# A change to a kernel

A Trainium2 kernel in raw Bass. Each change is traced through the code before it is run; then its result is given, and at the end why.

## The inputs

From the reference program:

~~~python
kernel_name = 'mk_gnn_preln_d1_gnn_r32_a22cc9'
_drawn_inputs = setup_inputs
def setup_inputs(seed: int=0):
    np.random.seed(seed)
    _w = jnp.asarray
    def _rec_inputs():
        import jax
        import jax.numpy as jnp
        _gk = jax.random.key(seed)
        x = -0.000202 + 1 * jax.random.normal(jax.random.fold_in(_gk, 1), (50000, 128), jnp.float32)
        src = jax.random.randint(jax.random.fold_in(_gk, 2), (25000,), 0, 50000, jnp.int32)
        dst = jnp.minimum((50000 * jax.random.uniform(jax.random.fold_in(_gk, 3), (25000,)) ** 2.0).astype(jnp.int32), 49999)
        _o = jnp.argsort(dst, stable=True)
        src = src[_o]
        dst = dst[_o]
        edge_weight = jax.random.uniform(jax.random.fold_in(_gk, 12), (25000,), jnp.float32, 0.0, 0.999998)
        return (x, src, dst, edge_weight)
    x, src, dst, edge_weight = _rec_inputs()
    def _L0_gnn_setup():
        import jax, jax.numpy as jnp
        import numpy as np
        N, E, H = (50000, 25000, 128)
        LN_EPS = 1e-05
        def layer_norm(x, gamma, beta):
            mu = jnp.mean(x, axis=-1, keepdims=True)
            var = jnp.mean((x - mu) ** 2, axis=-1, keepdims=True)
            return (x - mu) * jax.lax.rsqrt(var + LN_EPS) * gamma + beta
        key = jax.random.key(seed)
        ks = jax.random.split(key, 8)
        sc = 1.0 / np.sqrt(2 * H)
        return {'x': jax.random.normal(ks[0], (N, H), dtype=jnp.float32), 'edge_index': jax.random.randint(ks[1], (2, E), 0, N, dtype=jnp.int64), 'edge_weights': jax.random.uniform(ks[2], (E,), dtype=jnp.float32), 'msg_w': jax.random.normal(ks[3], (2 * H, H), dtype=jnp.float32) * sc, 'msg_b': jnp.zeros((H,), jnp.float32), 'msg_g': jnp.ones((H,), jnp.float32), 'msg_beta': jnp.zeros((H,), jnp.float32), 'upd_w': jax.random.normal(ks[4], (2 * H, H), dtype=jnp.float32) * sc, 'upd_b': jnp.zeros((H,), jnp.float32), 'upd_g': jnp.ones((H,), jnp.float32), 'upd_beta': jnp.zeros((H,), jnp.float32), 'gate_w': jax.random.normal(ks[5], (H, 1), dtype=jnp.float32) / np.sqrt(H), 'gate_b': jnp.zeros((1,), jnp.float32)}
    _L0_gnn_all = _L0_gnn_setup()
    _L0_gnn_in = {k: v for k, v in _L0_gnn_all.items() if k in ('msg_w', 'msg_b', 'msg_g', 'msg_beta', 'upd_w', 'upd_b', 'upd_g', 'upd_beta', 'gate_w', 'gate_b')}
    del _L0_gnn_all
    return {'x': x, 'src': src, 'dst': dst, 'edge_weight': edge_weight, 'L0_gnn_msg_w': _L0_gnn_in['msg_w'], 'L0_gnn_msg_b': _L0_gnn_in['msg_b'], 'L0_gnn_msg_g': _L0_gnn_in['msg_g'], 'L0_gnn_msg_beta': _L0_gnn_in['msg_beta'], 'L0_gnn_upd_w': _L0_gnn_in['upd_w'], 'L0_gnn_upd_b': _L0_gnn_in['upd_b'], 'L0_gnn_upd_g': _L0_gnn_in['upd_g'], 'L0_gnn_upd_beta': _L0_gnn_in['upd_beta'], 'L0_gnn_gate_w': _L0_gnn_in['gate_w'], 'L0_gnn_gate_b': _L0_gnn_in['gate_b']}
def setup_inputs(seed=0):
    import zlib
    import numpy as np
    out = dict(_drawn_inputs(seed))
    spreads = {'L0_gnn_msg_b': (0.0, 0.659),
     'L0_gnn_msg_g': (1.0, 0.6),
     'L0_gnn_msg_beta': (0.0, 0.8),
     'L0_gnn_upd_b': (0.0, 0.1),
     'L0_gnn_upd_g': (1.0, 0.2),
     'L0_gnn_upd_beta': (0.0, 0.276)}
    factors = {}
    for name, (base, spread) in spreads.items():
        noise = np.random.default_rng([zlib.crc32(name.encode()), seed]).standard_normal(out[name].shape)
        drawn = base * np.exp(spread * noise) if base else spread * noise
        out[name] = jnp.asarray(drawn.astype(out[name].dtype))
    for name, factor in factors.items():
        out[name] = (out[name] * factor).astype(out[name].dtype)
    return out
~~~

## The kernel

This version passes the check below. Parts that the changes do not touch are left out, as marked.

~~~python
from contextlib import ExitStack
import concourse.bass as bass
from concourse import mybir
N, E, H = 50000, 25000, 128
P = 128
G = 4
NG = -(-N // (P * G))
LAST_BASE = N - P * G
J = 196
EG = J // G
EPAD = P * J
FULL = E // J
REST = E - FULL * J
RING = 30
EPS = 1e-5
FAR = float(1 << 20)
NO_NODE = 1 << 17
XS = 8
BORDERS1, VIOLATIONS, FLAG, BORDERS2, MATRICES, INDICES, WEIGHTS = 3, 7, 8, 10, 14, 26, 34
f32, bf16, i32 = mybir.dt.float32, mybir.dt.bfloat16, mybir.dt.int32
u32, u8 = mybir.dt.uint32, mybir.dt.uint8
ALU, ACT, AX = mybir.AluOpType, mybir.ActivationFunctionType, mybir.AxisListType
class Group:
    def __init__(self, at, turn=None, un=0):
        self.at, self.turn, self.un = at, turn, un
    def back(self, k):
        return Group(self.at - k, self.turn, self.un)
    def times(self, c, d=0):
        return c * self.at + d if self.turn is None else self.turn * (c * self.un) + (c * self.at + d)
    def rounds(self, c, d=0, ring=4):
        a = c * (self.at // ring) + d
        return a if self.turn is None else self.turn * (c * self.un // ring) + a
class Steps:
    def __init__(self, sem, per):
        self.sem, self.per, self.eng, self.g, self.n = sem, per, None, None, 0
    def begin(self, eng, g):
        self.eng, self.g, self.n = eng, g, 0
    def mark(self, ins):
        self.n += 1
        assert self.n <= self.per
        ins.then_inc(self.sem, 1)
    def wait(self):
        self.eng.wait_ge(self.sem, self.g.times(self.per, self.n))
    def after(self, eng, g, n=None):
        eng.wait_ge(self.sem, g.times(self.per, self.per if n is None else n))
def run_steps(eng, step, n_groups, skew, lead, un):
    turns = (n_groups - 1 - lead) // un
    stop = lead + turns * un
    for s in range(lead):
        step(Group(s))
    with eng.Fori(0, turns) as i:
        for u in range(un):
            step(Group(lead + u, i, un))
    for s in range(stop, n_groups + skew):
        step(Group(s))
def live(g, n_groups):
    return g.turn is not None or 0 <= g.at < n_groups
def beyond(g, n):
    return g.turn is not None or g.at >= n
def build(nc, x, src, dst, edge_weight, msg_w, msg_b, msg_g, msg_beta, upd_w, upd_b, upd_g, upd_beta,
# ... lines 61 to 63 left out
    with ctx:
        def sb(name, shape, dt=f32):
            return ctx.enter_context(nc.sbuf_tensor(name, shape, dt))
        def sem(name):
            return ctx.enter_context(nc.semaphore(name))
        def sem4(name):
            return [sem(f"{name}{i}") for i in range(4)]
        sums_dram = nc.dram_tensor("running_sums", (EPAD, H), f32).ap()
        sorted_dram = nc.dram_tensor("sorted_edges", (EPAD, 4), i32).ap()
        ring = sb("ring", [P, RING * 2 * G * H])
        work = sb("work", [P, 14 * G * H])
        o = work[:, 0:4 * G * H].rearrange("p (a k h) -> p a k h", a=4, h=H)
        t_buf = work[:, 4 * G * H:8 * G * H].rearrange("p (a k h) -> p a k h", a=4, h=H)
        ht_dst = work[:, 8 * G * H:12 * G * H].rearrange("p (a f) -> p a f", a=4)
        ht_src = work[:, 12 * G * H:14 * G * H].rearrange("p (a f) -> p a f", a=2)
        hrow = sb("hrow", [P, 4, G, H])
        acc = sb("acc", [P, 4, G, H])
        at_ = sb("at", [P, 2, G * H])
        xload = sb("xload", [P, XS, G, H])
        junk = sb("junk", [P, 2, G, H], bf16)
        w_all = sb("w_all", [P, 4, H])
        w_u1 = sb("w_u1", [P, H + 1])
        w_ug = sb("w_ug", [P, H])
        g_msg = sb("g_msg", [P, H])
        be_msg = sb("be_msg", [P, H])
        g_upd = sb("g_upd", [P, H])
        be_upd = sb("be_upd", [P, H])
        ident = sb("ident", [P, P])
        ones = hrow[:, 0, 0, :]
        below = hrow[:, 0, 1, :]
        above = hrow[:, 0, 2, :]
        bias = hrow[0:1, 1:4, :, :].rearrange("p a b h -> p (a b h)")[:, 0:3 * (3 * H + 1)].rearrange(
            "p (c h) -> p c h", c=3)
        bias_sum = sb("bias_sum", [1, 2])
        bias_b = sb("bias_b", [1, 3, 3 * H + 1], bf16)
        bias3 = sb("bias3", [3, 3 * H + 1], bf16)
        ones3 = sb("ones3", [3, P], bf16)
        wmean = sb("wmean", [P, 4])
        st = sb("st", [P, 4, 2 * G, 6])
# ... lines 103 to 122 left out
        def pre(i, n=J):
            return prep[:, i * (J + 4):i * (J + 4) + n]
# ... lines 125 to 131 left out
        TAIL_SLOT = EG - RING
        tail_x, tail_h, tail_f, tail_a, tail_o = (
            ring[:, (TAIL_SLOT * 2 * G + k) * H:(TAIL_SLOT * 2 * G + k + 1) * H] for k in range(5))
# ... lines 135 to 141 left out
        pt = ctx.enter_context(nc.psum_tensor("pt", [P, 2, G * H], f32))
        pm = ctx.enter_context(nc.psum_tensor("pm", [P, G, H], f32))
        pa = ctx.enter_context(nc.psum_tensor("pa", [P, G * H], f32))
        py = ctx.enter_context(nc.psum_tensor("py", [P, 2, G, 2 * H], f32))
# ... lines 146 to 166 left out
        def stages(kind, names):
            return {n: Steps(sem(f"{kind}_{n}"), per) for n, per in names.items()}
# ... lines 169 to 183 left out
        nd = stages("node", common)
        tl = stages("tail", common)
        tl.update(stages("tail", {"msg": 1, "sum": 1, "aflip": 1, "at": 1}))
        ed = stages("edge", {**common, "h": 2, "ht": 1,
# ... lines 188 to 193 left out
                             "aflip": 1})
        def rows4(v):
            return v.rearrange("p (k h) -> p k h", h=H)
        def yg(g):
            return pm if g.at % 2 == 0 else rows4(pa[:, :])
        def slot(g, part, base=None, n=G):
            if g.turn is None:
                a = (g.at % RING) * 2 * G * H + part * G * H
                return rows4(ring[:, a:a + n * H])
            return rows4(ring[:, bass.ds(base + part * G * H, n * H)])
        def slot_base(eng, g):
            return None if g.turn is None else eng.snap((g.times(1) % RING) * (2 * G * H))
        def column(t, c, k):
            return t[:, c + k:c + k + 1] if isinstance(c, int) else t[:, bass.ds(c + k, 1)]
        def one_mark(L, eng, g, ins):
            L.begin(eng, g)
            L.mark(ins)
        def row_stats(L, g, rows, at):
            for m in range(rows.shape[1]):
                last = nc.vector.bn_stats(st[:, g.at % 4, at + m, :], rows[:, m, :])
            return last
        def aggregate(L, g, n):
            for m in range(n):
                last = nc.vector.bn_aggr(mv[:, (g.at + 1) % 4, m, :], st[:, g.at % 4, m, :])
            L.mark(last)
        def logs(act, d, s, k):
            one_mark(d["ln"], act, s, nc.scalar.activation(lnv[:, s.at % 4, 0:k], mv[:, s.at % 4, 0:k, 1], ACT.Ln,
                                                           bias=eps_col[:, :]))
        def rstds(act, d, s, k):
            act.wait_ge(d["ln"].sem, s.times(1, 1))
            one_mark(d["rstd"], act, s, nc.scalar.activation(rs[:, s.at % 4, 0:k], lnv[:, s.at % 4, 0:k], ACT.Exp,
                                                             scale=-0.5))
        def minus_mean(dve, d, g, n):
            d["rstd"].after(dve, g.back(-1))
            s4 = (g.at + 1) % 4
            one_mark(d["nb"], dve, g, nc.vector.scalar_tensor_tensor(
                nb[:, s4, 0:n], mv[:, s4, 0:n, 0], -1.0, rs[:, s4, 0:n], ALU.mult, ALU.mult))
        def h_rows(g, dest, rows, at):
            s4 = (g.at + 1) % 4
            for m in range(rows.shape[1]):
                last = nc.scalar.activation(dest[:, m, :], rows[:, m, :], ACT.Relu, bias=nb[:, s4, at + m:at + m + 1],
                                            scale=rs[:, s4, at + m:at + m + 1])
            return last
        def squares(prod, slot, at, n=G, j=0):
            for k in range(n):
                last = nc.scalar.activation(junk[:, j, k, :], prod[:, k, 0:H], ACT.Square, scale=float(H) ** -0.5,
                                            accum_out=mv[:, slot, at + k, 1:2])
            return last
        def post(act, d, g, slot, at, n=G):
            d["upd"].after(act, g)
            squares(py[:, g.at % 2], slot, at, n)
            one_mark(d["post"], act, g, nc.scalar.activation(ge[:, g.at % 2, 0:n], py[:, g.at % 2, 0:n, H], ACT.Exp,
                                                             scale=-1.0))
        def gated_relu(act, d, g, n=G):
            d["beta"].after(act, g)
            for k in range(n):
                last = nc.scalar.activation(t_buf[:, g.at % 4, k, :], t_buf[:, g.at % 4, k, :], ACT.Relu,
                                            scale=gt[:, g.at % 4, k:k + 1])
            one_mark(d["relu"], act, g, last)
        def gain(dve, d, g, which, n=G):
            L, b = d["gain"], g.at % 4
            if which == 0:
                d["post"].after(dve, g)
                L.begin(dve, g)
                L.mark(nc.vector.tensor_scalar(e1[:, b, 0:n], ge[:, g.at % 2, 0:n], 1.0, None, ALU.add))
            elif which == 1:
                L.wait()
                L.mark(nc.vector.reciprocal(gt[:, b, 0:n], e1[:, b, 0:n]))
            else:
                L.wait()
                L.mark(nc.vector.tensor_scalar(omg[:, b, 0:n], gt[:, b, 0:n], -1.0, 1.0, ALU.mult, ALU.add))
        def mix_row(g, k, h, xr, dest):
            return nc.vector.scalar_tensor_tensor(dest[:, k, :], h[:, k, :], omg[:, g.at % 4, k:k + 1], xr[:, k, :],
                                                  ALU.mult, ALU.add)
        def over_rows(v, n=G):
            return v[:, :].unsqueeze(1).to_broadcast([P, n, H])
        def by_std(t, prod, g, slot, at, second, op, n=G):
            for k in range(n):
                last = nc.vector.scalar_tensor_tensor(t[:, k, :], prod[:, k, 0:H], rs[:, slot, at + k:at + k + 1],
                                                      second[:, :], ALU.mult, op)
            return last
        def beta(dve, d, g, t, by, n=G, name="beta", after="gamma"):
            d[after].after(dve, g)
            one_mark(d[name], dve, g, nc.vector.tensor_tensor(t, t, over_rows(by, n), ALU.add))
        def final(pool, d, g, dest, n=G):
            d["relu"].after(pool, g)
            one_mark(d["final"], pool, g, nc.gpsimd.tensor_tensor(dest, dest, t_buf[:, g.at % 4, 0:n, :], ALU.add))
        block = ctx.enter_context(nc.Block())
        @block.sync
        def _(sp):
            sp.wait_ge(s_memset, 1)
            for dest, a in ((src_i, src), (dst_i, dst), (w_f, edge_weight)):
                sp.dma_start(dest[0:FULL, :], a[0:FULL * J].rearrange("(p j) -> p j", j=J)).then_inc(s_e, 16)
                sp.dma_start(dest[FULL:FULL + 1, 0:REST], a[FULL * J:E].rearrange("(p j) -> p j", p=1)).then_inc(s_e, 16)
            sp.dma_start(w_all[:, 0:2, :], msg_w.rearrange("(a p) h -> p a h", p=P)).then_inc(s_w, 16)
            sp.dma_start(w_all[:, 2:4, :], upd_w.rearrange("(a p) h -> p a h", p=P)).then_inc(s_w, 16)
            sp.dma_start(w_u1[:, H:H + 1], gate_w).then_inc(s_w, 16)
            sp.dma_start(bias[0:1, 0, 0:H], msg_b.rearrange("(a h) -> a h", a=1)).then_inc(s_w, 16)
            sp.dma_start(bias[0:1, 0, H:2 * H], upd_b.rearrange("(a h) -> a h", a=1)).then_inc(s_w, 16)
            sp.dma_start(bias[0:1, 0, 2 * H:2 * H + 1], gate_b.rearrange("(a h) -> a h", a=1)).then_inc(s_w, 16)
            for dest, a in ((g_msg, msg_g), (be_msg, msg_beta), (g_upd, upd_g), (be_upd, upd_beta)):
                sp.dma_start(dest[:, :], a.partition_broadcast(P)).then_inc(s_w, 16)
            sp.wait_ge(s_bsplit, 1)
            sp.dma_start(bias3[:, :], bias_b[0:1, :, :]).then_inc(s_b3, 16)
            def base(g):
                return LAST_BASE if g.turn is None and g.at == NG - 1 else g.times(P * G)
            def rows(t, g):
                b = base(g)
                v = t[b:b + P * G, :] if g.turn is None else t[bass.ds(b, P * G), :]
                return v.rearrange("(p k) h -> p k h", k=G)
            def node_step(s):
                if live(s, NG):
                    if beyond(s, XS):
                        nd["mix"].after(sp, s.back(XS))
                    sp.dma_start(xload[:, s.at % XS], rows(x, s)).then_inc(s_x[s.at % XS], 16)
                g = s.back(XS)
                if live(g, NG):
                    nd["final"].after(sp, g)
                    if g.turn is None and g.at == NG - 1:
                        q = g.back(1)
                        sp.wait_ge(s_st[q.at % 4], q.rounds(16, 16))
                    sp.dma_start(rows(out, g), o[:, g.at % 4]).then_inc(s_st[g.at % 4], 16)
            run_steps(sp, node_step, NG, XS, 9, 8)
            sums_v = sums_dram.rearrange("(p j) h -> p j h", j=J)
            def edge_step(g):
                ed["sum"].after(sp, g)
                c = g.times(G)
                v = sums_v[:, c:c + G, :] if g.turn is None else sums_v[:, bass.ds(c, G), :]
                sp.dma_start(v, acc[:, g.at % 4]).then_inc(s_sums[g.at % 4], 16)
            run_steps(sp, edge_step, EG, 0, 9, 4)
            for i in range(4):
                sp.wait_ge(s_st[i], 16 * len(range(i, NG, 4)))
                sp.wait_ge(s_sums[i], 16 * len(range(i, EG, 4)))
                sp.wait_ge(s_scat[i], 16 * G * len(range(i, EG, 4)))
            sp.wait_ge(s_to, 16)
        @block.gpsimd
        def _(pool):
            nc.gpsimd.memset(ones[:, :], 1.0)
            nc.gpsimd.memset(eps_col[:, :], EPS)
            nc.gpsimd.memset(ones3[:, :], 1.0)
            nc.gpsimd.iota(tidx[:, 2:3], [[0, 1]], base=0, channel_multiplier=J).then_inc(s_const, 1)
            pool.wait_ge(s_const, 1)
            nc.gpsimd.affine_select(out=ident[:, :], in_=ones[:, :], compare_op=ALU.is_equal, fill=0.0, base=0,
# ... lines 337 to 339 left out
            nc.gpsimd.affine_select(out=above[:, :], in_=ones[:, :], compare_op=ALU.is_gt, fill=0.0, base=0,
                                    pattern=[[-1, P]], channel_multiplier=1).then_inc(s_const, 1)
            pool.wait_ge(s_prep, FLAG)
            unordered = pool.value_load(flag_i[0:1, 0:1], min_val=0, max_val=1)
            with pool.If(unordered > 0):
# ... lines 345 to 347 left out
                with pool.Fori(0, J) as t:
                    nc.gpsimd.tensor_copy(stage_r[:, :], rank_i[:, bass.ds(t, 1)])
                    nc.gpsimd.tensor_copy(stage_e[:, :], rec[:, bass.ds(t * 4, 4)]).then_inc(s_stage, 1)
                    pool.wait_ge(s_stage, t + 1)
                    pool.reg_alu(last_row, last_row, EPAD - 1, ALU.min)
# ... lines 353 to 359 left out
            with pool.Else():
                pool.nop()
            pool.wait_ge(s_prep, INDICES)
            if_tail = dict(bounds_check=N - 1, oob_is_err=False)
            def gather(dest, rows, idx, s):
                pool.indirect_dma_start(out=dest, out_offset=None, in_=rows,
                                        in_offset=bass.IndirectOffsetOnAxis(ap=idx, axis=0),
                                        **(if_tail if rows is x else {})).then_inc(s, 16)
            def scatter(rows, idx, s):
                pool.indirect_dma_start(out=out, out_offset=bass.IndirectOffsetOnAxis(ap=idx, axis=0),
                                        in_=rows, in_offset=None, **if_tail).then_inc(s, 16)
            def gather_row(g, n):
                if n == 0 and g >= 4:
                    pool.wait_ge(s_gath[g % 4], 2 * G * 16 * (g // 4))
                c = g * G + n % G
                gather(slot(Group(g), n // G)[:, n % G, :], x, (gidx if n >= G else src_i)[:, c:c + 1], s_gath[g % 4])
            def gather_group(g):
                for n in range(2 * G):
                    gather_row(g, n)
            done = 0
            for g in range(NG):
                upto = min(RING * 2 * G, (g + 4) * RING * 2 * G // NG)
                for n in range(done, upto):
                    gather_row(n // (2 * G), n % (2 * G))
                done = upto
                final(pool, nd, Group(g), o[:, g % 4])
            for i in range(4):
                pool.wait_ge(s_st[i], 16 * len(range(i, NG, 4)))
            for g in range(EG):
                final(pool, ed, Group(g), o[:, g % 4])
                pool.wait_ge(ed["final"].sem, g + 1)
                for k in range(G):
                    c = g * G + k
# ... lines 393 to 397 left out
            for i in range(4):
                pool.wait_ge(s_sums[i], 16 * len(range(i, EG, 4)))
            gather(tail_f, sums_dram, tidx[:, 2:3], s_tf)
            final(pool, tl, Group(0), tail_o.unsqueeze(1), 1)
            pool.wait_ge(tl["final"].sem, 1)
            scatter(tail_o, tidx[:, 1:2], s_to)
            pool.wait_ge(s_to, 16)
        @block.vector
        def _(dve):
            prep_n = [0]
            def link(ins):
                prep_n[0] += 1
                ins.then_inc(s_prep, 1)
                dve.wait_ge(s_prep, prep_n[0])
# ... lines 412 to 437 left out
            with dve.If(unordered > 0):
                fall = [0]
                def flink(ins, n=None):
                    fall[0] += 1
                    ins.then_inc(s_fall, 1)
                    dve.wait_ge(s_fall, fall[0] if n is None else n)
                nc.vector.memset(keys[:, E:EPAD], float(NO_NODE))
                nc.vector.memset(rec[:, :], 0)
# ... lines 446 to 449 left out
                with dve.Fori(0, J) as t:
# ... lines 451 to 458 left out
                    nc.vector.tensor_scalar(key_cols[:, :, bass.ds(t, 1)], key_cols[:, :, bass.ds(t, 1)], 0.5, None,
                                            ALU.subtract)
                    nc.vector.tensor_tensor(col[:, 7:8], col[:, 4:5], col[:, 5:6], ALU.add).then_inc(s_fall, 1)
                    dve.wait_ge(s_fall, t * 3 + 3)
                    nc.vector.tensor_tensor(rank_i[:, bass.ds(t, 1)], col[:, 7:8], col[:, 6:7],
                                            ALU.add).then_inc(s_fall, 1)
                    dve.wait_ge(s_fall, t * 3 + 4)
                rec_v = rec[:, :].rearrange("p (j c) -> p j c", c=4)
# ... lines 467 to 527 left out
            for a in range(2):
                last = nc.vector.tensor_scalar(bias[0:1, 0, a * H:(a + 1) * H], bias[0:1, 0, a * H:(a + 1) * H],
                                               bias_sum[0:1, a:a + 1], None, ALU.subtract)
            link(last)
            nc.vector.tensor_copy(w_u1[:, 0:H], w_all[:, 2, :])
            nc.vector.tensor_tensor(w_ug[:, :], w_all[:, 2, :], g_upd[:, :], ALU.mult)
            link(nc.vector.tensor_tensor(bias[0:1, 0, 2 * H + 1:3 * H + 1], bias[0:1, 0, H:2 * H], g_upd[0:1, :], ALU.mult))
            link(nc.vector.tensor_copy(bias_b[0:1, 0, :], bias[0:1, 0, :]))
            link(nc.vector.tensor_tensor(bias[0:1, 1, :], bias[0:1, 0, :], bias_b[0:1, 0, :], ALU.subtract))
            link(nc.vector.tensor_copy(bias_b[0:1, 1, :], bias[0:1, 1, :]))
            link(nc.vector.tensor_tensor(bias[0:1, 2, :], bias[0:1, 1, :], bias_b[0:1, 1, :], ALU.subtract))
            nc.vector.tensor_copy(bias_b[0:1, 2, :], bias[0:1, 2, :]).then_inc(s_bsplit, 1)
            dve.wait_ge(s_bsplit, 1)
            assert prep_n[0] == WEIGHTS, prep_n
            def node_step(s):
                g = s.back(3)
                fin, new = live(g, NG), live(s, NG)
                if fin:
                    gain(dve, nd, g, 0)
                if new:
                    dve.wait_ge(s_x[s.at % XS], s.rounds(16, 16, XS))
                    L = nd["stats"]
                    row_stats(L, s, xload[:, s.at % XS, 0:1], 0)
                if fin:
                    gain(dve, nd, g, 1)
                if new:
                    row_stats(L, s, xload[:, s.at % XS, 1:2], 1)
                if fin:
                    gain(dve, nd, g, 2)
                if new:
                    L.begin(dve, s)
                    L.mark(row_stats(L, s, xload[:, s.at % XS, 2:4], 2))
                    L.wait()
                if live(s.back(1), NG):
                    minus_mean(dve, nd, s.back(1), G)
                if new:
                    aggregate(L, s, G)
                if fin:
                    if beyond(g, 4):
                        dve.wait_ge(s_st[g.at % 4], g.rounds(16))
                    nd["gain"].after(dve, g)
                    for k in range(G):
                        last = mix_row(g, k, hrow[:, g.at % 4], xload[:, g.at % XS], o[:, g.at % 4])
                    one_mark(nd["mix"], dve, g, last)
                    nd["rstd"].after(dve, s)
                    one_mark(nd["beta"], dve, g, by_std(t_buf[:, g.at % 4], yg(g), g, s.at % 4, G, be_upd, ALU.add))
            run_steps(dve, node_step, NG, 4, 9, 8)
            nc.vector.memset(acc[:, 3, G - 1, :], 0.0).then_inc(s_bsplit, 1)
            dve.wait_ge(s_bsplit, 2)
            for i in range(4):
                dve.wait_ge(s_st[i], 16 * len(range(i, NG, 4)))
            def edge_step(s):
                g, m = s.back(6), s.back(4)
# ... lines 581 to 583 left out
                if new:
                    dve.wait_ge(s_gath[s.at % 4], s.rounds(2 * G * 16, 2 * G * 16))
                    at = slot_base(dve, s)
                    L = ed["stats"]
# ... lines 588 to 597 left out
                if live(q, EG):
                    if beyond(q, 4):
                        dve.wait_ge(s_sums[q.at % 4], q.rounds(16))
                    ed["rstd"].after(dve, s)
                    one_mark(ed["gamma_m"], dve, q, by_std(acc[:, q.at % 4], pm, q, s.at % 4, 2 * G, g_msg, ALU.mult))
                if new:
                    L.begin(dve, s)
                    L.mark(row_stats(L, s, slot(s, 1, at), G))
                if fin:
                    if beyond(g, 4):
# ... lines 608 to 610 left out
                if summing:
# ... lines 612 to 614 left out
                    S = ed["sum"]
# ... lines 616 to 628 left out
                    L.wait()
                if fin:
                    ed["rstd"].after(dve, s)
                    one_mark(ed["gamma"], dve, g, by_std(t_buf[:, g.at % 4], py[:, g.at % 2], g, s.at % 4, 3 * G, g_upd, ALU.mult))
                if new:
                    aggregate(L, s, 2 * G)
                if live(q, EG):
                    beta(dve, ed, q, acc[:, q.at % 4], be_msg, G, "beta_m", "gamma_m")
                if fin:
                    beta(dve, ed, g, t_buf[:, g.at % 4], be_upd)
                if live(q, EG):
                    c = q.times(G)
# ... lines 641 to 649 left out
            L = tl["stats"]
# ... lines 651 to 662 left out
            tl["gain"].after(dve, z)
            one_mark(tl["mix"], dve, z, mix_row(z, 0, th, tx, tail_o.unsqueeze(1)))
            dve.wait_ge(tl["rstd"].sem, 2)
            one_mark(tl["gamma"], dve, z, by_std(t_buf[:, 0], py[:, 0], z, 2, 0, g_upd, ALU.mult, 1))
            beta(dve, tl, z, t_buf[:, 0, 0:1], be_upd, 1)
        @block.scalar
        def _(act):
            nc.scalar.preload_act_table_set("natural_log_exp_and_others")
            act.wait_ge(s_prep, WEIGHTS)
            def evacuate(d, g, dest, source, func, stage, flip):
                d[flip].after(act, g)
                one_mark(d[stage], act, g, nc.scalar.activation(dest, source, func))
            def node_step(s):
                if live(s.back(1), NG):
                    nd["stats"].after(act, s.back(1))
                if live(s.back(3), NG):
                    nd["post"].after(act, s.back(3))
                logs(act, nd, s, 2 * G)
                g = s.back(2)
                if live(g, NG):
                    evacuate(nd, g, ht_dst[:, g.at % 4, :], pt[:, g.at % 2, :], ACT.Copy, "ht", "flip")
                rstds(act, nd, s, 2 * G)
                if live(s.back(4), NG):
                    gated_relu(act, nd, s.back(4))
                if live(s.back(2), NG):
                    post(act, nd, s.back(2), (s.at + 1) % 4, G)
                g = s.back(1)
                if live(g, NG):
                    nd["nb"].after(act, g)
                    one_mark(nd["h"], act, g, h_rows(g, hrow[:, g.at % 4], xload[:, g.at % XS], 0))
            run_steps(act, node_step, NG, 4, 9, 8)
            def edge_step(s):
                if live(s.back(1), EG):
                    ed["stats"].after(act, s.back(1))
                if live(s.back(6), EG):
                    ed["post"].after(act, s.back(6))
                if live(s.back(3), EG):
                    ed["square_m"].after(act, s.back(3))
                logs(act, ed, s, 4 * G)
                g = s.back(2)
                if live(g, EG):
                    ed["flip"].after(act, g)
                    nc.scalar.activation(ht_src[:, g.at % 2, :], pt[:, 0, :], ACT.Copy)
                rstds(act, ed, s, 4 * G)
                if live(g, EG):
                    one_mark(ed["ht"], act, g, nc.scalar.activation(ht_dst[:, g.at % 4, :], pt[:, 1, :], ACT.Copy))
                if live(s.back(7), EG):
                    gated_relu(act, ed, s.back(7))
                if live(s.back(5), EG):
                    post(act, ed, s.back(5), (s.at + 1) % 4, 3 * G)
                g = s.back(1)
                if live(g, EG):
                    ed["nb"].after(act, g)
                    at = slot_base(act, g)
                    H_ = ed["h"]
                    H_.begin(act, g)
                    H_.mark(h_rows(g, hrow[:, g.at % 4], slot(g, 0, at), 0))
                if live(s.back(2), EG):
                    ed["msg"].after(act, s.back(2))
                    one_mark(ed["square_m"], act, s.back(2), squares(pm, (s.at + 1) % 4, 2 * G, G, 1))
                if live(g, EG):
                    H_.mark(h_rows(g, h_dst[:, g.at % XS], slot(g, 1, at), G))
                g = s.back(4)
                if live(g, EG):
                    evacuate(ed, g, at_[:, g.at % 2, :], pa[:, :], ACT.Copy, "at", "aflip")
            run_steps(act, edge_step, EG, 7, 9, 8)
            z = Group(0)
            tl["stats"].after(act, z)
            one_mark(tl["ln"], act, z, nc.scalar.activation(lnv[:, 1, 0:1], mv[:, 1, 0:1, 1], ACT.Ln, bias=eps_col[:, :]))
            tl["ln"].after(act, z)
            one_mark(tl["rstd"], act, z, nc.scalar.activation(rs[:, 1, 0:1], lnv[:, 1, 0:1], ACT.Exp, scale=-0.5))
# ... lines 734 to 738 left out
            tl["post"].after(act, z)
            nc.scalar.activation(lnv[:, 2, 0:1], mv[:, 2, 0:1, 1], ACT.Ln, bias=eps_col[:, :]).then_inc(tl["ln"].sem, 1)
            act.wait_ge(tl["ln"].sem, 2)
            nc.scalar.activation(rs[:, 2, 0:1], lnv[:, 2, 0:1], ACT.Exp, scale=-0.5).then_inc(tl["rstd"].sem, 1)
            gated_relu(act, tl, z, 1)
        @block.tensor
        def _(pe):
            def flip(dest, rows):
                for k in range(rows.shape[1]):
                    last = nc.tensor.transpose(dest[:, k * H:(k + 1) * H], rows[:, k, :], ident[:, :])
                return last
            def add_bias(dest, lo, hi):
                return nc.tensor.matmul(dest, ones3[:, :], bias3[:, lo:hi], start=False, stop=True)
            def spread(dest, column_spread):
                return nc.tensor.matmul(dest, column_spread, ident[:, :], start=True, stop=True)
            pe.wait_ge(s_const, 2)
            pe.wait_ge(s_prep, BORDERS1)
            spread(pm[:, 0, :], dbf).then_inc(s_prep_pe, 1)
            pe.wait_ge(s_prep, VIOLATIONS)
            nc.tensor.matmul(pm[0:1, 2, 0:1], col[:, 2:3], ones[:, 0:1], start=True, stop=True).then_inc(s_prep_pe, 1)
            pe.wait_ge(s_prep, BORDERS2)
            spread(pm[:, 0, :], dbf)
            spread(pm[:, 1, :], dbl).then_inc(s_prep_pe, 1)
            pe.wait_ge(s_prep, MATRICES)
            nc.tensor.matmul(pm[:, 2, 0:1], carry_m[:, :], col[:, 9:10], start=True, stop=True)
            nc.tensor.matmul(pm[:, 2, 1:2], m2, col[:, 10:11], start=True, stop=True).then_inc(s_prep_pe, 1)
            pe.wait_ge(s_b3, 16)
            pe.wait_ge(s_prep, WEIGHTS)
            def node_step(s):
                g = s.back(2)
                if live(g, NG):
                    nd["ht"].after(pe, g)
                    if beyond(g, 2):
                        nd["beta"].after(pe, g.back(2))
                    for k in range(G):
                        cols = ht_dst[:, g.at % 4, k * H:(k + 1) * H]
                        nc.tensor.matmul(py[:, g.at % 2, k, 0:H + 1], cols, w_u1[:, :], start=True, stop=False)
                        add_bias(py[:, g.at % 2, k, 0:H + 1], H, 2 * H + 1)
                        nc.tensor.matmul(yg(g)[:, k, :], cols, w_ug[:, :], start=True, stop=False)
                        last = add_bias(yg(g)[:, k, :], 2 * H + 1, 3 * H + 1)
                    one_mark(nd["upd"], pe, g, last)
                g = s.back(1)
                if live(g, NG):
                    nd["h"].after(pe, g)
                    one_mark(nd["flip"], pe, g, flip(pt[:, g.at % 2, :], hrow[:, g.at % 4]))
            run_steps(pe, node_step, NG, 2, 9, 8)
            def edge_step(s):
                g = s.back(2)
                if live(g, EG):
                    ed["ht"].after(pe, g)
                    if beyond(g, 1):
                        ed["gamma_m"].after(pe, g.back(1))
                    else:
                        nd["beta"].after(pe, Group(NG - 1))
                    for k in range(G):
                        nc.tensor.matmul(pm[:, k, :], ht_src[:, g.at % 2, k * H:(k + 1) * H], w_all[:, 0, :],
                                         start=True, stop=False)
                        nc.tensor.matmul(pm[:, k, :], ht_dst[:, g.at % 4, k * H:(k + 1) * H], w_all[:, 1, :],
                                         start=False, stop=False)
                        last = add_bias(pm[:, k, :], 0, H)
                    one_mark(ed["msg"], pe, g, last)
                g = s.back(4)
                if live(g, EG):
                    ed["sum"].after(pe, g)
                    one_mark(ed["aflip"], pe, g, flip(pa[:, :], acc[:, g.at % 4]))
                g = s.back(1)
                if live(g, EG):
                    ed["h"].after(pe, g)
                    flip(pt[:, 0, :], hrow[:, g.at % 4])
                    one_mark(ed["flip"], pe, g, flip(pt[:, 1, :], h_dst[:, g.at % XS]))
                g = s.back(4)
                if live(g, EG):
                    if beyond(g, 2):
                        ed["gamma"].after(pe, g.back(2))
                    ed["at"].after(pe, g)
                    for k in range(G):
                        nc.tensor.matmul(py[:, g.at % 2, k, 0:H + 1], ht_dst[:, g.at % 4, k * H:(k + 1) * H],
                                         w_u1[:, :], start=True, stop=False)
                        nc.tensor.matmul(py[:, g.at % 2, k, 0:H], at_[:, g.at % 2, k * H:(k + 1) * H], w_all[:, 3, :],
                                         start=False, stop=False)
                        last = add_bias(py[:, g.at % 2, k, 0:H + 1], H, 2 * H + 1)
                    one_mark(ed["upd"], pe, g, last)
            run_steps(pe, edge_step, EG, 4, 9, 8)
            z = Group(0)
            nc.tensor.matmul(pm[:, 0, :], carry_m[:, :], acc[:, (EG - 1) % 4, G - 1, :], start=True, stop=True
                             ).then_inc(tl["msg"].sem, 1)
            tl["h"].after(pe, z)
            nc.tensor.transpose(pt[:, 0, 0:H], tail_h, ident[:, :]).then_inc(tl["flip"].sem, 1)
            pe.wait_ge(tl["sum"].sem, 1)
            nc.tensor.transpose(pa[:, 0:H], tail_a, ident[:, :]).then_inc(tl["aflip"].sem, 1)
            tl["ht"].after(pe, z)
            tl["at"].after(pe, z)
            nc.tensor.matmul(py[:, 0, 0, 0:H + 1], ht_dst[:, 0, 0:H], w_u1[:, :], start=True, stop=False)
            nc.tensor.matmul(py[:, 0, 0, 0:H], at_[:, 1, 0:H], w_all[:, 3, :], start=False, stop=False)
            add_bias(py[:, 0, 0, 0:H + 1], H, 2 * H + 1).then_inc(tl["upd"].sem, 1)
INPUTS = ["x", "src", "dst", "edge_weight"] + ["L0_gnn_" + n for n in (
    "msg_w", "msg_b", "msg_g", "msg_beta", "upd_w", "upd_b", "upd_g", "upd_beta", "gate_w", "gate_b")]
def kernel(**inputs):
    import numpy as np
    import concourse.bacc as bacc
    from concourse.bass_utils import run_bass_kernel_spmd
    nc = bacc.Bacc("TRN2", target_bir_lowering=False, num_devices=1)
    arrays, args = {}, []
    for name in INPUTS:
        a = np.ascontiguousarray(inputs[name])
        arrays[f"in_{name}"] = a
        args.append(nc.dram_tensor(f"in_{name}", a.shape, mybir.dt.from_np(a.dtype), kind="ExternalInput").ap())
    out = nc.dram_tensor("out", (N, H), f32, kind="ExternalOutput").ap()
    build(nc, *args, out)
    r = run_bass_kernel_spmd(nc, [arrays], core_ids=[0])
    return r.results[0]["out"]
~~~

## The check

Each version is built for the chip and then run in the instruction-level simulator with its race detector on. The run must end, and the outputs must be finite and agree with the reference within bounds. A version can fail by a data race, a semaphore race, a deadlock, NaN or inf, wrong values, a read of memory that it has not written, or a refusal by the build. The simulator fills memory that was never written with NaN and refuses most reads of bytes that still belong to an earlier tile. The race detector takes semaphore waits and drains, with what follows from them, as order. Queue order serves between TensorE's matmuls and transposes, except in the row-tile case below; on another engine it does not order a compute instruction's write after an earlier compute instruction's read, whatever the distance. It also counts as data races, when nothing orders them, two engines on one PSUM bank and 32-partition quadrant, reads included; two matmuls from different row tiles of one tiling mode into one bank and quadrant; and two Pool instructions in which different Q7 cores both read or both write the same 16 partitions, the cores being counted from each operand's start partition. A wait on an engine's compute instruction covers its earlier compute instructions. Most reads of SBUF or PSUM bytes last written under another tensor's name are refused, padding included.

## Change 1, to the kernel above

~~~diff
--- before.py
+++ after.py
@@ -16,7 +16,7 @@
 FAR = float(1 << 20)
 NO_NODE = 1 << 17
 XS = 8
-BORDERS1, VIOLATIONS, FLAG, BORDERS2, MATRICES, INDICES, WEIGHTS = 3, 7, 8, 10, 14, 26, 34
+BORDERS1, VIOLATIONS, FLAG, BORDERS2, MATRICES, INDICES, WEIGHTS = 3, 7, 8, 10, 14, 26, 33
 f32, bf16, i32 = mybir.dt.float32, mybir.dt.bfloat16, mybir.dt.int32
 u32, u8 = mybir.dt.uint32, mybir.dt.uint8
 ALU, ACT, AX = mybir.AluOpType, mybir.ActivationFunctionType, mybir.AxisListType
@@ -83,7 +83,6 @@
         junk = sb("junk", [P, 2, G, H], bf16)
         w_all = sb("w_all", [P, 4, H])
         w_u1 = sb("w_u1", [P, H + 1])
-        w_ug = sb("w_ug", [P, H])
         g_msg = sb("g_msg", [P, H])
         be_msg = sb("be_msg", [P, H])
         g_upd = sb("g_upd", [P, H])
@@ -92,11 +91,11 @@
         ones = hrow[:, 0, 0, :]
         below = hrow[:, 0, 1, :]
         above = hrow[:, 0, 2, :]
-        bias = hrow[0:1, 1:4, :, :].rearrange("p a b h -> p (a b h)")[:, 0:3 * (3 * H + 1)].rearrange(
+        bias = hrow[0:1, 1:4, :, :].rearrange("p a b h -> p (a b h)")[:, 0:3 * (2 * H + 1)].rearrange(
             "p (c h) -> p c h", c=3)
         bias_sum = sb("bias_sum", [1, 2])
-        bias_b = sb("bias_b", [1, 3, 3 * H + 1], bf16)
-        bias3 = sb("bias3", [3, 3 * H + 1], bf16)
+        bias_b = sb("bias_b", [1, 3, 2 * H + 1], bf16)
+        bias3 = sb("bias3", [3, 2 * H + 1], bf16)
         ones3 = sb("ones3", [3, P], bf16)
         wmean = sb("wmean", [P, 4])
         st = sb("st", [P, 4, 2 * G, 6])
@@ -194,8 +193,6 @@
                              "aflip": 1})
         def rows4(v):
             return v.rearrange("p (k h) -> p k h", h=H)
-        def yg(g):
-            return pm if g.at % 2 == 0 else rows4(pa[:, :])
         def slot(g, part, base=None, n=G):
             if g.turn is None:
                 a = (g.at % RING) * 2 * G * H + part * G * H
@@ -267,17 +264,17 @@
                                                   ALU.mult, ALU.add)
         def over_rows(v, n=G):
             return v[:, :].unsqueeze(1).to_broadcast([P, n, H])
-        def by_std(t, prod, g, slot, at, second, op, n=G):
+        def by_std(t, prod, slot, at, row, n=G):
             for k in range(n):
                 last = nc.vector.scalar_tensor_tensor(t[:, k, :], prod[:, k, 0:H], rs[:, slot, at + k:at + k + 1],
-                                                      second[:, :], ALU.mult, op)
+                                                      row[:, :], ALU.mult, ALU.mult)
             return last
         def beta(dve, d, g, t, by, n=G, name="beta", after="gamma"):
             d[after].after(dve, g)
             one_mark(d[name], dve, g, nc.vector.tensor_tensor(t, t, over_rows(by, n), ALU.add))
-        def final(pool, d, g, dest, n=G):
-            d["relu"].after(pool, g)
-            one_mark(d["final"], pool, g, nc.gpsimd.tensor_tensor(dest, dest, t_buf[:, g.at % 4, 0:n, :], ALU.add))
+        def final(eng, vec, d, g, dest, n=G):
+            d["relu"].after(eng, g)
+            one_mark(d["final"], eng, g, vec.tensor_tensor(dest, dest, t_buf[:, g.at % 4, 0:n, :], ALU.add))
         block = ctx.enter_context(nc.Block())
         @block.sync
         def _(sp):
@@ -382,11 +379,10 @@
                 for n in range(done, upto):
                     gather_row(n // (2 * G), n % (2 * G))
                 done = upto
-                final(pool, nd, Group(g), o[:, g % 4])
+                final(pool, nc.gpsimd, nd, Group(g), o[:, g % 4])
             for i in range(4):
                 pool.wait_ge(s_st[i], 16 * len(range(i, NG, 4)))
             for g in range(EG):
-                final(pool, ed, Group(g), o[:, g % 4])
                 pool.wait_ge(ed["final"].sem, g + 1)
                 for k in range(G):
                     c = g * G + k
@@ -398,7 +394,6 @@
             for i in range(4):
                 pool.wait_ge(s_sums[i], 16 * len(range(i, EG, 4)))
             gather(tail_f, sums_dram, tidx[:, 2:3], s_tf)
-            final(pool, tl, Group(0), tail_o.unsqueeze(1), 1)
             pool.wait_ge(tl["final"].sem, 1)
             scatter(tail_o, tidx[:, 1:2], s_to)
             pool.wait_ge(s_to, 16)
@@ -530,8 +525,6 @@
                                                bias_sum[0:1, a:a + 1], None, ALU.subtract)
             link(last)
             nc.vector.tensor_copy(w_u1[:, 0:H], w_all[:, 2, :])
-            nc.vector.tensor_tensor(w_ug[:, :], w_all[:, 2, :], g_upd[:, :], ALU.mult)
-            link(nc.vector.tensor_tensor(bias[0:1, 0, 2 * H + 1:3 * H + 1], bias[0:1, 0, H:2 * H], g_upd[0:1, :], ALU.mult))
             link(nc.vector.tensor_copy(bias_b[0:1, 0, :], bias[0:1, 0, :]))
             link(nc.vector.tensor_tensor(bias[0:1, 1, :], bias[0:1, 0, :], bias_b[0:1, 0, :], ALU.subtract))
             link(nc.vector.tensor_copy(bias_b[0:1, 1, :], bias[0:1, 1, :]))
@@ -540,7 +533,7 @@
             dve.wait_ge(s_bsplit, 1)
             assert prep_n[0] == WEIGHTS, prep_n
             def node_step(s):
-                g = s.back(3)
+                g = s.back(4)
                 fin, new = live(g, NG), live(s, NG)
                 if fin:
                     gain(dve, nd, g, 0)
@@ -565,13 +558,14 @@
                 if fin:
                     if beyond(g, 4):
                         dve.wait_ge(s_st[g.at % 4], g.rounds(16))
+                    nd["rstd"].after(dve, s)
+                    one_mark(nd["gamma"], dve, g, by_std(t_buf[:, g.at % 4], py[:, g.at % 2], s.at % 4, G, g_upd))
                     nd["gain"].after(dve, g)
                     for k in range(G):
                         last = mix_row(g, k, hrow[:, g.at % 4], xload[:, g.at % XS], o[:, g.at % 4])
                     one_mark(nd["mix"], dve, g, last)
-                    nd["rstd"].after(dve, s)
-                    one_mark(nd["beta"], dve, g, by_std(t_buf[:, g.at % 4], yg(g), g, s.at % 4, G, be_upd, ALU.add))
-            run_steps(dve, node_step, NG, 4, 9, 8)
+                    beta(dve, nd, g, t_buf[:, g.at % 4], be_upd)
+            run_steps(dve, node_step, NG, 5, 9, 8)
             nc.vector.memset(acc[:, 3, G - 1, :], 0.0).then_inc(s_bsplit, 1)
             dve.wait_ge(s_bsplit, 2)
             for i in range(4):
@@ -599,7 +593,7 @@
                     if beyond(q, 4):
                         dve.wait_ge(s_sums[q.at % 4], q.rounds(16))
                     ed["rstd"].after(dve, s)
-                    one_mark(ed["gamma_m"], dve, q, by_std(acc[:, q.at % 4], pm, q, s.at % 4, 2 * G, g_msg, ALU.mult))
+                    one_mark(ed["gamma_m"], dve, q, by_std(acc[:, q.at % 4], pm, s.at % 4, 2 * G, g_msg))
                 if new:
                     L.begin(dve, s)
                     L.mark(row_stats(L, s, slot(s, 1, at), G))
@@ -629,11 +623,13 @@
                     L.wait()
                 if fin:
                     ed["rstd"].after(dve, s)
-                    one_mark(ed["gamma"], dve, g, by_std(t_buf[:, g.at % 4], py[:, g.at % 2], g, s.at % 4, 3 * G, g_upd, ALU.mult))
+                    one_mark(ed["gamma"], dve, g, by_std(t_buf[:, g.at % 4], py[:, g.at % 2], s.at % 4, 3 * G, g_upd))
                 if new:
                     aggregate(L, s, 2 * G)
                 if live(q, EG):
                     beta(dve, ed, q, acc[:, q.at % 4], be_msg, G, "beta_m", "gamma_m")
+                if live(s.back(7), EG):
+                    final(dve, nc.vector, ed, s.back(7), o[:, (s.at - 7) % 4])
                 if fin:
                     beta(dve, ed, g, t_buf[:, g.at % 4], be_upd)
                 if live(q, EG):
@@ -663,8 +659,9 @@
             tl["gain"].after(dve, z)
             one_mark(tl["mix"], dve, z, mix_row(z, 0, th, tx, tail_o.unsqueeze(1)))
             dve.wait_ge(tl["rstd"].sem, 2)
-            one_mark(tl["gamma"], dve, z, by_std(t_buf[:, 0], py[:, 0], z, 2, 0, g_upd, ALU.mult, 1))
+            one_mark(tl["gamma"], dve, z, by_std(t_buf[:, 0], py[:, 0], 2, 0, g_upd, 1))
             beta(dve, tl, z, t_buf[:, 0, 0:1], be_upd, 1)
+            final(dve, nc.vector, tl, z, tail_o.unsqueeze(1), 1)
         @block.scalar
         def _(act):
             nc.scalar.preload_act_table_set("natural_log_exp_and_others")
@@ -675,22 +672,22 @@
             def node_step(s):
                 if live(s.back(1), NG):
                     nd["stats"].after(act, s.back(1))
-                if live(s.back(3), NG):
-                    nd["post"].after(act, s.back(3))
+                if live(s.back(4), NG):
+                    nd["post"].after(act, s.back(4))
                 logs(act, nd, s, 2 * G)
+                if live(s.back(5), NG):
+                    gated_relu(act, nd, s.back(5))
+                rstds(act, nd, s, 2 * G)
                 g = s.back(2)
                 if live(g, NG):
                     evacuate(nd, g, ht_dst[:, g.at % 4, :], pt[:, g.at % 2, :], ACT.Copy, "ht", "flip")
-                rstds(act, nd, s, 2 * G)
-                if live(s.back(4), NG):
-                    gated_relu(act, nd, s.back(4))
-                if live(s.back(2), NG):
-                    post(act, nd, s.back(2), (s.at + 1) % 4, G)
+                if live(s.back(3), NG):
+                    post(act, nd, s.back(3), (s.at + 1) % 4, G)
                 g = s.back(1)
                 if live(g, NG):
                     nd["nb"].after(act, g)
                     one_mark(nd["h"], act, g, h_rows(g, hrow[:, g.at % 4], xload[:, g.at % XS], 0))
-            run_steps(act, node_step, NG, 4, 9, 8)
+            run_steps(act, node_step, NG, 5, 9, 8)
             def edge_step(s):
                 if live(s.back(1), EG):
                     ed["stats"].after(act, s.back(1))
@@ -717,14 +714,14 @@
                     H_ = ed["h"]
                     H_.begin(act, g)
                     H_.mark(h_rows(g, hrow[:, g.at % 4], slot(g, 0, at), 0))
-                if live(s.back(2), EG):
-                    ed["msg"].after(act, s.back(2))
-                    one_mark(ed["square_m"], act, s.back(2), squares(pm, (s.at + 1) % 4, 2 * G, G, 1))
                 if live(g, EG):
                     H_.mark(h_rows(g, h_dst[:, g.at % XS], slot(g, 1, at), G))
                 g = s.back(4)
                 if live(g, EG):
                     evacuate(ed, g, at_[:, g.at % 2, :], pa[:, :], ACT.Copy, "at", "aflip")
+                if live(s.back(2), EG):
+                    ed["msg"].after(act, s.back(2))
+                    one_mark(ed["square_m"], act, s.back(2), squares(pm, (s.at + 1) % 4, 2 * G, G, 1))
             run_steps(act, edge_step, EG, 7, 9, 8)
             z = Group(0)
             tl["stats"].after(act, z)
@@ -747,8 +744,10 @@
                 for k in range(rows.shape[1]):
                     last = nc.tensor.transpose(dest[:, k * H:(k + 1) * H], rows[:, k, :], ident[:, :])
                 return last
-            def add_bias(dest, lo, hi):
-                return nc.tensor.matmul(dest, ones3[:, :], bias3[:, lo:hi], start=False, stop=True)
+            def put_bias(dest, lo, hi):
+                n = dest.shape[1]
+                nc.tensor.matmul(dest, ones3[:, :], bias3[:, lo:hi].unsqueeze(1).to_broadcast([3, n, hi - lo]),
+                                 start=True, stop=False)
             def spread(dest, column_spread):
                 return nc.tensor.matmul(dest, column_spread, ident[:, :], start=True, stop=True)
             pe.wait_ge(s_const, 2)
@@ -769,13 +768,12 @@
                 if live(g, NG):
                     nd["ht"].after(pe, g)
                     if beyond(g, 2):
-                        nd["beta"].after(pe, g.back(2))
+                        nd["gamma"].after(pe, g.back(2))
+                    for k in range(0, G, 2):
+                        put_bias(py[:, g.at % 2, k:k + 2, 0:H + 1], H, 2 * H + 1)
                     for k in range(G):
-                        cols = ht_dst[:, g.at % 4, k * H:(k + 1) * H]
-                        nc.tensor.matmul(py[:, g.at % 2, k, 0:H + 1], cols, w_u1[:, :], start=True, stop=False)
-                        add_bias(py[:, g.at % 2, k, 0:H + 1], H, 2 * H + 1)
-                        nc.tensor.matmul(yg(g)[:, k, :], cols, w_ug[:, :], start=True, stop=False)
-                        last = add_bias(yg(g)[:, k, :], 2 * H + 1, 3 * H + 1)
+                        last = nc.tensor.matmul(py[:, g.at % 2, k, 0:H + 1], ht_dst[:, g.at % 4, k * H:(k + 1) * H],
+                                                w_u1[:, :], start=False, stop=k % 2 == 1)
                     one_mark(nd["upd"], pe, g, last)
                 g = s.back(1)
                 if live(g, NG):
@@ -788,14 +786,12 @@
                     ed["ht"].after(pe, g)
                     if beyond(g, 1):
                         ed["gamma_m"].after(pe, g.back(1))
-                    else:
-                        nd["beta"].after(pe, Group(NG - 1))
+                    put_bias(pm[:, :, :], 0, H)
                     for k in range(G):
                         nc.tensor.matmul(pm[:, k, :], ht_src[:, g.at % 2, k * H:(k + 1) * H], w_all[:, 0, :],
-                                         start=True, stop=False)
-                        nc.tensor.matmul(pm[:, k, :], ht_dst[:, g.at % 4, k * H:(k + 1) * H], w_all[:, 1, :],
                                          start=False, stop=False)
-                        last = add_bias(pm[:, k, :], 0, H)
+                        last = nc.tensor.matmul(pm[:, k, :], ht_dst[:, g.at % 4, k * H:(k + 1) * H], w_all[:, 1, :],
+                                                start=False, stop=k == G - 1)
                     one_mark(ed["msg"], pe, g, last)
                 g = s.back(4)
                 if live(g, EG):
@@ -810,13 +806,16 @@
                 if live(g, EG):
                     if beyond(g, 2):
                         ed["gamma"].after(pe, g.back(2))
+                    else:
+                        nd["gamma"].after(pe, Group(NG - 1))
                     ed["at"].after(pe, g)
+                    for k in range(0, G, 2):
+                        put_bias(py[:, g.at % 2, k:k + 2, 0:H + 1], H, 2 * H + 1)
                     for k in range(G):
-                        nc.tensor.matmul(py[:, g.at % 2, k, 0:H + 1], ht_dst[:, g.at % 4, k * H:(k + 1) * H],
-                                         w_u1[:, :], start=True, stop=False)
                         nc.tensor.matmul(py[:, g.at % 2, k, 0:H], at_[:, g.at % 2, k * H:(k + 1) * H], w_all[:, 3, :],
                                          start=False, stop=False)
-                        last = add_bias(py[:, g.at % 2, k, 0:H + 1], H, 2 * H + 1)
+                        last = nc.tensor.matmul(py[:, g.at % 2, k, 0:H + 1], ht_dst[:, g.at % 4, k * H:(k + 1) * H],
+                                                w_u1[:, :], start=False, stop=k % 2 == 1)
                     one_mark(ed["upd"], pe, g, last)
             run_steps(pe, edge_step, EG, 4, 9, 8)
             z = Group(0)
@@ -828,9 +827,10 @@
             nc.tensor.transpose(pa[:, 0:H], tail_a, ident[:, :]).then_inc(tl["aflip"].sem, 1)
             tl["ht"].after(pe, z)
             tl["at"].after(pe, z)
-            nc.tensor.matmul(py[:, 0, 0, 0:H + 1], ht_dst[:, 0, 0:H], w_u1[:, :], start=True, stop=False)
+            put_bias(py[:, 0, 0:1, 0:H + 1], H, 2 * H + 1)
             nc.tensor.matmul(py[:, 0, 0, 0:H], at_[:, 1, 0:H], w_all[:, 3, :], start=False, stop=False)
-            add_bias(py[:, 0, 0, 0:H + 1], H, 2 * H + 1).then_inc(tl["upd"].sem, 1)
+            nc.tensor.matmul(py[:, 0, 0, 0:H + 1], ht_dst[:, 0, 0:H], w_u1[:, :], start=False, stop=True
+                             ).then_inc(tl["upd"].sem, 1)
 INPUTS = ["x", "src", "dst", "edge_weight"] + ["L0_gnn_" + n for n in (
     "msg_w", "msg_b", "msg_g", "msg_beta", "upd_w", "upd_b", "upd_g", "upd_beta", "gate_w", "gate_b")]
 def kernel(**inputs):
~~~

### Trace

1. Hunks in order.
 - WEIGHTS 34→33.
 - w_ug dropped; bias, bias_b, bias3 narrowed to 2H+1 = 257 columns.
 - yg dropped, so the node phase leaves pm and pa.
 - by_std signature; final takes an engine.
 - Pool loses its edge and tail finals but keeps the waits.
 - One link and two products go.
 - DVE node lag 3→4, skew 5: gamma, mix, then beta.
 - Edge and tail call sites; DVE final for group s-7; tail final on DVE.
 - Act node: post at lag 3, relu at lag 5 before rstds, ht after rstds.
 - Act edge: square_m moved to the end.
 - put_bias opens each PSUM bank; PE waits move to gamma.

2. Prep count. Two tensor_tensor calls go, one of them inside link, so 34-1 = 33, and the assert agrees. INDICES = 26 precedes the removal. The unlinked w_u1 copy is covered by the following link. bias holds msg_b, upd_b and gate_b, exactly 257 written columns; 3*257 = 771 fits the 1536 elements of hrow[0:1,1:4].

3. PSUM shapes. py has 256 fp32 per k, so k:k+2 is one 2 KiB bank. put_bias writes columns 0..128 and 256..384 there, 258 columns, from a rhs of [3,2,129] with step 0. For pm, 4*128 = 512 columns fill one bank. The tail uses n = 1. All stay within one bank, and the moving operand is at most 512 columns.

4. Does a start clear a neighbour's partial sum? The Trainium skill's PSUM page says first_mm clears the whole bank's bits in the written quadrants. The only start is the put_bias, first in its bank; it then sets bits on both k ranges. Every later matmul has start=False and adds. The edge at_ matmul covers 0:H only; column H keeps bias and gets ht@gate. The second put_bias (k=2) is another bank. Stop has no effect by that page. ones3 and bias3 start at partition 0, so all K=3 matmuls are one row tile; the K=128 ones are another tiling mode.

5. Does nd have "gamma"? tl is stages("tail", common) plus msg, sum, aflip and at, and marks tl["gamma"]; hence gamma is in common, one mark.

6. Node slots. post(g) at act step g+3 writes mv[(g+4)%4, G+k]; logs(g+4) reads slot (g+4)%4 after nd["post"].after(s.back(4)); DVE at s=g+4 reads rs[s%4, G+k]. For g=0 that is slot 0 at step 4; for g=97, step 101 slot 1. Consistent. Early logs read entries post has not written (slot 3 at step 3 is new). The fill of mv is in left-out lines. The edge phase also needs one: its step 3 reads 3G.. of slot 3 before post's first write at step 5.

7. ge has two slots. post(g) at act step g+3 overwrites the value of g-2, read by gain 0 in DVE step g+2. Act has waited stats(s-1) = step g+2, and gain 0 precedes that mark. At s=99 stats(98) is not live: post(96) against gain of 94 in DVE step 98. There gated_relu(94) waits beta(94) first, and beta follows the gain. At s=100, beta(95) does the same for post(97).

8. hrow: mix(g) now reads slot g%4 in DVE step g+4. Act rewrites it with h(g+4) at step g+5 after nb(g+4), marked in DVE step g+5, later than mix. gt: gain for g follows post(g) at act step g+3, while relu(g-4) ran at step g+1. omg is DVE only, used within the step.

9. t_buf: gamma(g) follows `dve.wait_ge(s_st[g.at % 4], g.rounds(16))`; for g=4 that is 16, the store of group 0, after final(0), after relu(0). beta waits gamma, so the read after write is closed. Relu waits beta. xload: SP reloads after mix(s-8), DVE step s-4, and DVE needs x(s) only at step s.

10. py: PE for g waits gamma(g-2); that gamma waited rstd(g+2), after act post(g-2) at step g+1. Both readers are finished. Act and DVE never share the bank: gamma(g) waits rstd(g+4), after post(g). Edge g=0,1 waits nd gamma 98. pm and pa have no node users now, so the removed beta wait guarded nothing left; prep's use precedes WEIGHTS.

11. Is there a node cycle? Act step s: stats(s-1), own post, beta(s-5) from DVE step s-1, flip(s-2) from PE step s-1, upd(s-3) from PE step s-1, then nb(s-1) from DVE step s. DVE gives nb after rstd(s), already emitted. PE step s needs ht(s-2) and gamma(s-4), DVE step s, itself needing rstd(s) and the store of group s-8. No cycle. At the end act runs to s=102 for relu(97), DVE 101 serves group 97, and rstd has 103 marks against a need of 102.

12. Same-engine hazards on act: rstds(s) rewrites rs[s%4], read by h_rows at step s-4+1 or earlier of that slot; the post.after(s-4) wait names an instruction of step s-1 and covers it. mv rewritten by squares at step s was read by logs(s-3), covered by its ln wait. Step 102 now runs relu before rstds, so s_st no longer covers rstds(102). It reads lnv[2]; edge logs(2) rewrites that after stats(1), and DVE has by then met ed rstd(1). logs(102) reading mv[2] precedes relu(97) and is covered by DVE's s_st waits.

13. Edge final on DVE. It waits relu(s-7), given in act step s before post and nb; relu needs beta(s-7) from DVE step s-1. No cycle. RAW on o: the earlier Pool final waited relu only, and relu waits beta(g), so whatever order mix had to that mark holds for DVE too; the mix placement itself is in left-out lines. Pool scatters after final >= g+1. The rewrite of o for g+4 depends on the scatter wait, left out at 608-610.

14. Does DVE reach s=55 for group 48? Its edge run_steps is left out. Act uses 7, and the printed node skews matched act's (4 and 4, now 5 and 5) even though DVE lagged by 3. A skew of 6 would starve Pool at 49; the printed lines do not show it.

15. square_m after `at`: act waits aflip(s-4), needing sum(s-4). That sum is in DVE step s, which uses rstd(s), not square_m(s-2). PE's msg(s-2) precedes and needs gamma_m(s-3), on rstd(s) too. pm is freed by gamma_m, which follows the logs that waited square_m. Closed.

16. Tail: DVE final waits relu, itself after beta, later than mix. Pool issues the tail_f gather with no dependence on tail final, then waits. Tail gamma on t_buf[0] against final(48): Pool waits final 49 before that gather, whose data feed tail sum and py.

17. Values: node t = py*rs*g_upd + be_upd, what the folded weights computed. Bias is added once per bank.

18. Forecast: no failure found. The riskiest access is the DVE final reading o and t_buf, closed by `d["relu"].after(eng, g)`; the remaining doubt is the unseen edge skew. A pass is expected.

Verdict before the run: it passes the check (chance of passing: 87 in 100).

### Result

The version passed the check.

## Why change 1 passed

A near version failed with a data race:

~~~text
RaceCondition: Single-core race (core 0)
WRITE(work) without proper synchronization with prior op READ(work) which is Pool instruction #22, but this WRITE is only synchronized with Pool instructions through #12.
Prior Instruction I-530 :  PL TensorTensor wait:S[node_relu]>=1 out=[dt.float32@work_set:[[7168, 128], [1, 512]]] in=[dt.float32@work_set:[[7168, 128], [1, 512]], dt.float32@work_set+2048:[[7168, 128], [1, 512]]] op=AluOpType.add  update:S[node_final]++1
[cut]
~~~

From that version to this one:

~~~diff
--- before.py
+++ after.py
@@ -557,8 +557,8 @@
                     aggregate(L, s, G)
                 if fin:
+                    if beyond(g, 4):
+                        dve.wait_ge(s_st[g.at % 4], g.rounds(16))
                     nd["rstd"].after(dve, s)
                     one_mark(nd["gamma"], dve, g, by_std(t_buf[:, g.at % 4], py[:, g.at % 2], s.at % 4, G, g_upd))
-                    if beyond(g, 4):
-                        dve.wait_ge(s_st[g.at % 4], g.rounds(16))
                     nd["gain"].after(dve, g)
                     for k in range(G):
~~~

The new node order writes `t_buf` first: gamma for group g goes into `t_buf[:, g.at % 4]` before the mix. For group 4 that slot still belongs to group 0 until Pool's `final` has read it. The line that keeps this right is `dve.wait_ge(s_st[g.at % 4], g.rounds(16))`, now ahead of gamma. `g.rounds(16)` is 16 for group 4, the store of group 0, and SP issues that store only after `nd["final"].after(sp, g)`. So the wait orders both `o` and `t_buf`.

The near version keeps the wait but puts it after gamma, where it still guards `o` but comes too late for gamma's write of `t_buf`. Its message names I-530, Pool's add with `wait:S[node_relu]>=1`, which reads `work` at element 0 and at element 2048. Element 2048 is 4*512, slot 0 of `t_buf`, so this is group 0's final. The message is cut before the writer; likely it is gamma of group 4. The waits left in front of gamma do not reach this Pool instruction; `nd["rstd"].after(dve, s)`, for one, is a wait on ScalarE.

The deciding rule comes from the check and its message: a write needs a semaphore wait or a drain, or what follows from them, that covers another engine's earlier read of those bytes. The Trainium skill's overview likewise says that engines run in parallel and synchronise only through semaphores. In the kernel before the change, the same wait stood before the mix and before the write of `t_buf`.

On a chip. No chip run of this version is shown, and a pass in the simulator leaves that open.

The trace in hindsight. The forecast was right. Step 9 decided it: it names the store wait, the value 16 and the chain store, final, relu for `t_buf`, which is what the near version breaks. Step 18 instead ranked the edge final on DVE as riskiest.

Step 12 is false in "read by h_rows at step s-4+1": `h_rows` at act step s' reads slot s' % 4, so the earlier reader of slot s % 4 is at step s-4. The wait on post(s-4), from step s-1, still covers it.

The pass settles for the simulator the open doubts on the fill of mv (step 6), the edge skew (step 14), and the mix placement and slot reuse (step 13). Steps 12 and 15 also rest on left-out lines: where edge `minus_mean` stands, q and the summing block.

To carry over. When a reorder makes a different buffer the first one rewritten in a step, check that the wait covering the other engine's last read of that slot stands before the new first write, and follow that wait back to the read.
